# A change to a kernel

A Trainium2 kernel in raw Bass. Each change is traced through the code before it is run; then its result is given, and at the end why.

## The inputs

From the reference program:

~~~python
kernel_name = 'mk_conv_preact_d2_conv_nchw8_r2_1a1ac5'
~~~

The reference program's inputs, by name, type and shape:

~~~text
x: float32 [2, 8, 256, 512]
L0_conv_Wq: float32 [8, 256, 256]
L0_conv_bq: float32 [8, 256]
L0_conv_q_conv_w: float32 [8, 8, 1, 7]
L0_conv_q_conv_b: float32 [8]
L0_conv_Wk: float32 [8, 256, 256]
L0_conv_bk: float32 [8, 256]
L0_conv_k_conv_w: float32 [8, 8, 1, 7]
L0_conv_k_conv_b: float32 [8]
L0_conv_Wv: float32 [8, 256, 256]
L0_conv_bv: float32 [8, 256]
L0_conv_v_conv_w: float32 [8, 8, 1, 7]
L0_conv_v_conv_b: float32 [8]
L0_conv_Wo: float32 [8, 256, 256]
L0_conv_bo: float32 [8, 256]
L0_conv_o_conv_w: float32 [8, 8, 1, 1]
L0_conv_o_conv_b: float32 [8]
L1_conv_weight: float32 [8, 8, 3, 3]
L1_conv_bias: float32 [8]
~~~

## The kernel

This version passes the check below. Parts that the changes do not touch are left out, as marked.

~~~python
import math
from contextlib import ExitStack
import numpy as np
import concourse.bass as bass
from concourse import mybir
FP32 = mybir.dt.float32
BF16 = mybir.dt.bfloat16
ALU = mybir.AluOpType
ACT = mybir.ActivationFunctionType
AX = mybir.AxisListType
B, C, F, W = 2, 8, 256, 512
P = 128
HEADS = 8
DH = F // HEADS
GROUPS = 4
CPG = C // GROUPS
FH = F // P
# ... lines 18 to 26 left out
OR = KR - 3
# ... lines 28 to 47 left out
def sphere_plan():
    taps = sphere_taps()
    windows, polar, entries = [], [], []
    def add_entry(used):
        coef = np.zeros((3, 3, KR, OR))
        for slot, h, k in used:
# ... lines 54 to 85 left out
SPHERE_WINDOWS, SPHERE_POLAR, SPHERE_SIDE, SPHERE_CENTRE = sphere_plan()
# ... lines 87 to 106 left out
def rope_tables():
    inv = (np.float32(1.0) / np.float32(10000.0) ** (np.arange(0, DH, 2, dtype=np.float32) / np.float32(DH))).astype(np.float32)
# ... lines 109 to 111 left out
    sin = sin * np.where(np.arange(DH) % 2 == 0, -1.0, 1.0)[:, None]
    scale = 1.0 / math.sqrt(F)
    out = []
    for t in (cos, sin):
        t = np.tile(np.stack([t * scale, t], 1), (P // DH, 1, 1)).reshape(P, 2, 1, 2, WPAD // 2)
# ... lines 117 to 132 left out
    def sb(name, shape, dt=FP32):
        return ctx.enter_context(nc.sbuf_tensor(name, shape, dt))
    def ps(name, shape):
        return ctx.enter_context(nc.psum_tensor(name, shape, FP32))
    def sem(name):
        return ctx.enter_context(nc.semaphore(name))
    return sb, ps, sem
def used(n):
    return not isinstance(n, int) or n > 0
# ... lines 142 to 144 left out
def project(nc, T, Y, band, qk_bias, v_bias):
    with ExitStack() as ctx:
        sb, ps, sem = allocators(nc, ctx)
# ... lines 148 to 175 left out
        ones_set = sem("p_ones_set")
# ... lines 177 to 227 left out
        def _(act):
# ... lines 229 to 239 left out
            def high_part(i, cc):
                act.wait_ge(w_in[cc], 16 * (i + 1))
                act.wait_ge(acc_full[cc], 1 + i * B * WT)
                nc.scalar.activation(wh[cc][:], w[cc][:], ACT.Copy).then_inc(wh_done, 1)
            for cc in range(2):
                high_part(0, cc)
# ... lines 246 to 248 left out
            for k, (b, g) in enumerate(ORDER):
# ... lines 250 to 256 left out
                nc.scalar.activation(xh[:, t0:t0 + GT, :], x[:, t0:t0 + GT, :], ACT.Copy).then_inc(x_hi, 1)
# ... lines 258 to 260 left out
            for cc in range(2):
                load_bias(1, cc)
                high_part(1, cc)
            with act.Fori(2, C // 2) as i:
                for cc in range(2):
                    load_weights(i, cc)
                    load_bias(i, cc)
                    high_part(i, cc)
        @block.gpsimd
        def _(pool):
            nc.gpsimd.memset(ones[:], 1.0 / P).then_inc(ones_set, 1)
            nc.gpsimd.memset(zero[:], 0.0).then_inc(zero_set, 1)
            for i in range(C // 2):
                for cc in range(2):
                    pool.wait_ge(wh_done, 2 * i + cc + 1)
                    nc.gpsimd.tensor_tensor(wl[cc][:], w[cc][:], wh[cc][:], ALU.subtract).then_inc(w_split, 1)
                for k in range(EARLY + 2 * i, min(EARLY + 2 * i + 2, len(ORDER))):
# ... lines 278 to 282 left out
                    nc.gpsimd.tensor_tensor(xl[:, t0:t0 + GT, :], x[:, t0:t0 + GT, :], xh[:, t0:t0 + GT, :], ALU.subtract).then_inc(x_lo, 1)
        @block.vector
        def _(v):
# ... lines 286 to 296 left out
            nc.vector.tensor_tensor(dev[:], mv[:, :, 0], acc[WT - 1][:, 0, 0:B * GROUPS], ALU.subtract).then_inc(group_stats, 1)
# ... lines 298 to 308 left out
            def low_part(k):
                b, g = ORDER[k]
                t0 = (b * C + g * CPG) * FH
                v.wait_ge(x_hi, k + 1)
                nc.vector.tensor_tensor(xl[:, t0:t0 + GT, :], x[:, t0:t0 + GT, :], xh[:, t0:t0 + GT, :], ALU.subtract).then_inc(x_lo, 1)
# ... lines 314 to 317 left out
            for k in range(EARLY):
                low_part(k)
# ... lines 320 to 329 left out
        def _(pe):
            primed(pe, acc_full, 1)
            pe.wait_ge(ones_set, 1)
# ... lines 333 to 337 left out
            with pe.Fori(0, C // 2) as i:
                for cc in range(2):
                    pe.wait_ge(w_split, 2 * i + cc + 1)
                    for b in range(B):
                        pe.wait_ge(x_lo, i * 2 + b + 1)
                        for t in range(WT):
                            n = (i * 2 + cc) * B + b
                            pe.wait_ge(y_ready[t], 1 + n)
                            for half in range(2):
                                cols = slice(half * (QKV // 2), (half + 1) * (QKV // 2))
                                for fh in range(FH):
# ... lines 349 to 354 left out
                                    last = nc.tensor.matmul(out, lo, wh[cc][:, fh, cols], start=False, stop=fh == FH - 1)
                            last.then_inc(acc_full[cc], 1)
def convolve(nc, T, Y, QK, V, band, qk_bias, v_bias):
    with ExitStack() as ctx:
        sb, ps, sem = allocators(nc, ctx)
# ... lines 360 to 416 left out
        def _(sp):
# ... lines 418 to 421 left out
            def load_and_store(b, i):
                for j in range(RW):
# ... lines 424 to 428 left out
                    elif used(i):
# ... lines 430 to 456 left out
        def _(v):
# ... lines 458 to 484 left out
            def low(r, x):
                v.wait_ge(hi_done, item(r, x) + 1)
                v.wait_ge(lo_stored[x], START + 16 * OI * (r - LEAD))
                nc.vector.tensor_tensor(flat(lo[x]), values(r, x), flat(hi[x]), ALU.subtract).then_inc(lo_done, 1)
# ... lines 489 to 534 left out
                    with pool.Fori(first, first + 2) as r:
                        products(r, tables)
                else:
                    for r in range(first, first + 2):
                        products(r, tables)
        @block.scalar
        def _(act):
            LAST = ROUNDS + LEAD - 1
            primed(act, [v_read] + hi_stored + lo_stored, START)
            act.dma_start(cos[:], T["cos"]).then_inc(tables_in, 16)
            act.dma_start(sin[:], T["sin"]).then_inc(tables_in, 16)
            def windows(r, js):
                for j in js:
                    s = j % SLOTS
                    act.wait_ge(acc_full, START + r * RW + j + 1)
                    act.wait_ge(v_stored[j % LOADED], START + 16 * uses(r, j, LOADED))
                    nc.scalar.activation(vout[j % LOADED][:], acc_v[s][0:C * OW, 0:F], ACT.Identity, bias=v_bias[:]).then_inc(v_read, 1)
            def take(r, x, done):
                act.wait_ge(qk_read, START + done)
                act.wait_ge(lo_done, START + item(r, x) - 1)
                nc.scalar.activation(straight[x][:].rearrange("p o k w -> p (o k w)"),
                                     qk[:, bass.ds(((r - LEAD) >> 1) & 1, 1), bass.ds((r & 1) * (2 * OI) + x * OI, OI)].rearrange("p a o k w -> p (a o k w)"),
                                     ACT.Copy).then_inc(item_taken, 1)
            def store(r, x, part, parts, stored):
                b, half, o = ((r - LEAD) >> 2) & 1, ((r - LEAD) >> 1) & 1, (r & 1) * (2 * OI) + x * OI
                for m in range(OI):
                    act.dma_start(QK[bass.ds(b, 1), bass.ds(o + m, 1), part, :, :, bass.ds(half * CW, CW)].rearrange("a o k (f p) w -> p (a o k f) w", p=P),
                                  parts[x][:, m]).then_inc(stored[x], 16)
            def high(r, x):
                act.wait_ge(rope_done, START + item(r, x) + 1)
                act.wait_ge(hi_stored[x], START + 16 * OI * (r - LEAD))
                nc.scalar.activation(flat(hi[x]), values(r, x), ACT.Copy).then_inc(hi_done, 1)
            def store_high(r, x):
                act.wait_ge(hi_done, item(r, x) + 1)
                store(r, x, 0, hi, hi_stored)
            def store_low(r, x):
                act.wait_ge(lo_done, START + item(r, x) + 1)
                store(r, x, 1, lo, lo_stored)
            def full_round(r, done, first=False, convolving=True):
                if convolving:
                    windows(r, range(0, 4))
                if not first:
                    high(r - 1, 1)
                if taken(r, 1):
                    take(r, 1, done)
                if not first:
                    store_high(r - 1, 1)
                    store_low(r - 1, 1)
                if convolving:
                    windows(r, range(4, 10))
                high(r, 0)
                if convolving:
                    windows(r, range(10, RW))
                if convolving:
                    take(r + 1, 0, done + RW)
                store_high(r, 0)
                store_low(r, 0)
            with act.Fori(0, LEAD) as r:
                windows(r, range(RW))
            take(LEAD, 0, LEAD * RW)
            full_round(LEAD, LEAD * RW, first=True)
            with act.Fori(LEAD + 1, ROUNDS) as r:
                full_round(r, r * RW)
            for r in range(ROUNDS, ROUNDS + LEAD):
                full_round(r, ROUNDS * RW, convolving=False)
            high(LAST, 1)
            store_high(LAST, 1)
            store_low(LAST, 1)
            for s in range(2):
                act.wait_ge(hi_stored[s], START + 16 * OI * ROUNDS)
                act.wait_ge(lo_stored[s], START + 16 * OI * ROUNDS)
def attend(nc, T, QK, V, Z, mixing):
    with ExitStack() as ctx:
        sb, ps, sem = allocators(nc, ctx)
        wmix, bmix, group, slot, side, centre, w_side, w_centre = mixing
        QT = W // P
        STEPS = HEADS * QT
        CHANNELS = 2
        UNITS = B * CHANNELS
        ITERATIONS = C // CHANNELS
# ... lines 615 to 622 stand in the diff
        q = [sb(f"a_q{u}", [SHIFTED, HEADS, W], BF16) for u in range(UNITS)]
        k = [sb(f"a_k{u}", [SHIFTED, HEADS, W], BF16) for u in range(UNITS)]
        v = [sb(f"a_v{s}", [P, QT, F]) for s in range(2)]
        vp = [sb(f"a_vp{s}", [P, QT * HEADS, DV + DH], BF16) for s in range(2)]
        wo = [sb(f"a_wo{s}", [P, FH, F]) for s in range(CHANNELS)]
        bo = [sb(f"a_bo{s}", [P, FH]) for s in range(CHANNELS)]
# ... lines 629 to 637 stand in the diff
        row = [ps(f"a_row{s}", [P, W]) for s in range(2)]
        col = [ps(f"a_col{s}", [P, W]) for s in range(2)]
        mix = [ps(f"a_mix{s}", [P, QT, DV]) for s in range(2)]
        turned = ps("a_turned", [2 * HEADS, W])
        out = ps("a_out", [P, W])
        const_in = sem("a_const_in")
        wzero = sem("a_wzero")
# ... lines 645 to 650 stand in the diff
        wo_in = [sem(f"a_wo_in{s}") for s in range(CHANNELS)]
        v_hi = sem("a_v_hi")
        v_lo = sem("a_v_lo")
        row_full = sem("a_row_full")
        max_done = sem("a_max_done")
        max_hi = sem("a_max_hi")
        max_split = sem("a_max_split")
        max_turned = sem("a_max_turned")
# ... lines 659 to 668 stand in the diff
        out_full = sem("a_out_full")
# ... lines 670 to 679 stand in the diff
        assert TAIL + 2 * 2 * FH + 2 < BODY
        def pipeline(engine, ops):
            at = [[f for p, f in ops if p == t] for t in range(2 * BODY)]
            for t in range(BODY):
                for f in at[t]:
                    f(0)
            with engine.Fori(0, ITERATIONS - 1) as i:
                for t in range(BODY):
                    for f in at[BODY + t]:
                        f(i)
                    for f in at[t]:
                        f(i + 1)
            for t in range(BODY, 2 * BODY):
                for f in at[t]:
                    f(ITERATIONS - 1)
        def steps(first, emit, kinds=range(QT)):
            return [(STEPS * u + first + t, lambda i, u=u, t=t: emit(i, u, t // QT, t % QT))
                    for u in range(UNITS) for t in range(STEPS) if t % QT in kinds]
        def heads(first, emit):
            return [(STEPS * u + first + QT * h, lambda i, u=u, h=h: emit(i, u, h)) for u in range(UNITS) for h in range(HEADS)]
        def units(first, emit):
            return [(STEPS * u + first, lambda i, u=u: emit(i, u)) for u in range(UNITS)]
        def tails(first, emit, kinds=range(2 * FH)):
            return [(STEPS * u + first + 2 * j, lambda i, u=u, j=j: emit(i, u, j)) for u in range(UNITS) for j in kinds]
        block = ctx.enter_context(nc.Block())
        @block.sync
        def _(sp):
            sp.dma_start(ident[:], T["ident"]).then_inc(const_in, 16)
            def load(i):
                for u in range(UNITS):
                    s, c, unit = u % B, CHANNELS * i + u // B, UNITS * i + u
                    if used(unit - UNITS + 1):
                        sp.wait_ge(col_full, STEPS * (unit - UNITS + 1))
                    src = QK[s, bass.ds(c, 1), :, :, :, 0:W].rearrange("a p k (h d) w -> p k (a d) h w", d=DH)
                    for r, (qpart, kpart) in enumerate(((0, 0), (0, 1), (1, 0))):
                        sp.dma_start(q[u][r * DH:(r + 1) * DH], src[qpart, 0]).then_inc(qk_in[u], 16)
# ... lines 716 to 721 stand in the diff
                            sp.wait_ge(out_kept, 2 * FH * (unit - UNITS + 1))
                        sp.dma_start(wo[u // B][:], T["w_o"][bass.ds(c, 1)].rearrange("a (h p) f -> p (a h) f", p=P)).then_inc(wo_in[u // B], 16)
                        sp.dma_start(bo[u // B][:], T["b_o"][bass.ds(c, 1)].rearrange("a p h -> p (a h)")).then_inc(wo_in[u // B], 16)
            load(0)
            sp.wait_ge(wzero, 1)
            for r in range(KR):
                sp.dma_start(wmix[r * C:(r + 1) * C, r * C:(r + 1) * C], T["w_mix"]).then_inc(mixing_in, 16)
            sp.dma_start(bmix[:], T["b_mix"].rearrange("(a c) n -> a c n", a=1).broadcast_to([KR, C, 1])).then_inc(mixing_in, 16)
            sp.dma_start(group[:], T["same_group"]).then_inc(mixing_in, 16)
            sp.dma_start(slot[:], T["slot"]).then_inc(mixing_in, 16)
            for kx in range(3):
                for ky in range(3):
                    to = w_centre if kx == 1 else w_side
                    p0 = (ky if kx == 1 else kx // 2 * 3 + ky) * KR
                    sp.dma_start(to[p0:p0 + KR], T["w_sphere"][kx, ky:ky + 1].broadcast_to([KR, C, C])).then_inc(mixing_in, 16)
            sp.dma_start(side[:], T["side"]).then_inc(mixing_in, 16)
            sp.dma_start(centre[:], T["centre"]).then_inc(mixing_in, 16)
            with sp.Fori(1, ITERATIONS) as i:
                load(i)
            sp.wait_ge(mixing_in, 16 * (KR + 2 + 3 + 9))
        @block.tensor
# ... lines 743 to 749 stand in the diff
                    pe.wait_ge(qk_in[u], 16 * QK_LOADS * (i + 1))
                if used(step - 1):
                    pe.wait_ge(max_done, step - 1)
                nc.tensor.matmul(row[qt % 2][:], q[u][0:KROWS, h, qt * P:(qt + 1) * P], k[u][0:KROWS, h, :],
                                 start=True, stop=True).then_inc(row_full, 1)
            def turn_max(i, u):
                unit = UNITS * i + u
                pe.wait_ge(max_split, unit + 1)
                if used(unit):
                    pe.wait_ge(max_kept, unit)
                for qt in range(QT):
                    last = nc.tensor.matmul(turned[:, qt * P:(qt + 1) * P], maxparts[u][:, :, qt], ident16[:], start=True, stop=True)
                last.then_inc(max_turned, 1)
# ... lines 763 to 768 stand in the diff
                nc.tensor.matmul(col[kt % 2][:], k[u][:, h, kt * P:(kt + 1) * P], q[u][:, h, :],
                                 start=True, stop=True).then_inc(col_full, 1)
            def mix_step(i, u, h, qt):
                head = HEADS * (UNITS * i + u) + h
# ... lines 773 to 790 stand in the diff
                    pe.wait_ge(normed, HEADS * (unit + 1))
                if used(2 * FH * unit + j):
                    pe.wait_ge(out_kept, 2 * FH * unit + j)
                if j < FH:
                    for qt in range(QT):
                        last = nc.tensor.transpose(out[:, qt * P:(qt + 1) * P], o[u % 2][:, qt, j * P:(j + 1) * P], ident[:])
                else:
                    fo = j - FH
                    if fo == 0:
                        pe.wait_ge(wo_in[u // B], 32 * (i + 1))
                    for fh in range(FH):
                        last = nc.tensor.matmul(out[:], wo[u // B][:, fh, fo * P:(fo + 1) * P], oT[:, fh, :],
                                                start=fh == 0, stop=fh == FH - 1)
                last.then_inc(out_full, 1)
            pipeline(pe, units(SPLIT + 1, turn_max) + steps(EXP, col_scores) + steps(0, row_scores) + steps(MIX, mix_step)
                     + tails(TAIL, tail))
        @block.vector
# ... lines 808 to 817 stand in the diff
                nc.vector.reduce_max(negmax[u][:, QT * h + qt:QT * h + qt + 1], row[qt % 2][:], AX.X, negate=True).then_inc(max_done, 1)
            def split_max(i, u):
                unit = UNITS * i + u
                high, low = (maxparts[u][:, n * HEADS:(n + 1) * HEADS, :].rearrange("p h t -> p (h t)") for n in range(2))
                ve.wait_ge(max_done, STEPS * (unit + 1))
# ... lines 823 to 837 stand in the diff
            def norm(i, u, h):
                unit, head = UNITS * i + u, HEADS * (UNITS * i + u) + h
                if h == 0 and used(unit - 1):
                    ve.wait_ge(out_full, 2 * FH * (unit - 2) + FH)
# ... lines 842 to 858 stand in the diff
                nc.scalar.activation(maxrows[u][:], turned[:], ACT.Copy).then_inc(max_kept, 1)
            def load_max(i, u):
                act.wait_ge(max_kept, UNITS * i + u + 1)
# ... lines 862 to 879 stand in the diff
                if j < FH:
                    nc.scalar.activation(oT[:, j, :], out[:], ACT.Copy).then_inc(out_kept, 1)
                else:
                    if used(unit):
                        act.wait_ge(z_stored[j - FH], 16 * unit)
                    nc.scalar.activation(z[j - FH][:], out[:], ACT.Identity, bias=bo[u // B][:, j - FH:j - FH + 1]).then_inc(out_kept, 1)
            def store_z(i, u, j):
                unit, fo = UNITS * i + u, j - FH
                act.wait_ge(out_kept, 2 * FH * unit + j + 1)
# ... lines 889 to 914 stand in the diff
        wmix, bmix, group, slot, side, centre, w_side, w_centre = mixing
        NB = F // KR
        U = 4
        TURNS = NB // 2 // U
        START = 2 * U
        z = [sb(f"r_z{s}", [P, 2, W]) for s in range(U)]
        x = [sb(f"r_x{s}", [P, 2, W]) for s in range(U)]
        x1 = [sb(f"r_x1{s}", [P, 2, NEAR + W + NEAR]) for s in range(U)]
        stats = sb("r_stats", [P, B, NB, 6])
        mv = sb("r_mv", [P, B, 2])
        small = sb("r_small", [P, 8, B])
        out = sb("r_out", [P, B, 2])
        l_side = sb("r_l_side", [P, C, P])
        l_centre = sb("r_l_centre", [P, C, P])
        acc = [ps(f"r_acc{s}", [P, W]) for s in range(4)]
        made = [ps(f"r_made{s}", [P, CHUNK * OR]) for s in range(2)]
        sums = ps("r_sums", [P, 2, B])
        KS = 2 * 3 * KR
        KC = 3 * KR
        z_in = [sem(f"r_z_in{s}") for s in range(U)]
        x_in = [sem(f"r_x_in{s}") for s in range(U)]
        acc_full = sem("r_acc_full")
        x1_ready = sem("r_x1_ready")
        wrapped = sem("r_wrapped")
        stats_done = sem("r_stats_done")
        x1_stored = [sem(f"r_x1_stored{s}") for s in range(U)]
        l_ready = sem("r_l_ready")
        made_full = sem("r_made_full")
        mat_hi = sem("r_mat_hi")
        mat_lo = sem("r_mat_lo")
        aggregated = sem("r_aggregated")
        summed = sem("r_summed")
        dve = sem("r_dve")
        std_ready = sem("r_std_ready")
        s_stored = sem("r_s_stored")
        block = ctx.enter_context(nc.Block())
        def pairs(engine):
            for b in range(B):
                with engine.Fori(0, TURNS) as i:
                    for s in range(U):
                        yield b, i, s, (b * TURNS + i) * U + s
        def matrices(b, i, s, n, emit):
            for e in range(2):
                emit(e, 2 * s + e, b * TURNS + i, 2 * n + e)
        def of_channel(mat, o, chunk):
            return mat[:, bass.ds(chunk * CHUNK, CHUNK), o::C].rearrange("p e h -> p (e h)")
        assert CHUNKS == B * TURNS and 2 * U == C
        @block.sync
        def _(sp):
            for b, i, s, n in pairs(sp):
                rows = bass.ds((i * U + s) * 2 * KR, 2 * KR)
                sp.wait_ge(acc_full, START + 2 * (n - U) + 2)
                sp.dma_start(z[s][:], Z[b, rows].rearrange("(t h) c w -> (h c) t w", t=2)).then_inc(z_in[s], 16)
                sp.wait_ge(x1_ready, START + 2 * (n - U) + 2)
                for t in range(2):
                    sp.dma_start(x[s][:, t, :], T["x"][b, :, bass.ds(((i * U + s) * 2 + t) * KR, KR)].rearrange("c h w -> h c w")).then_inc(x_in[s], 16)
        @block.tensor
        def _(pe):
            primed(pe, [acc_full], START)
            pe.wait_ge(l_ready, 2 * C)
            def make(e, o, chunk, k):
                pe.wait_ge(mat_lo, START + k - 1)
                cols = bass.ds(chunk * (CHUNK * OR), CHUNK * OR)
                nc.tensor.matmul(made[e][:], l_side[0:KS, o, :], side[0:KS, cols],
                                 start=True, stop=False)
                nc.tensor.matmul(made[e][:], l_centre[0:KC, o, :], centre[0:KC, cols],
                                 start=False, stop=True).then_inc(made_full, 1)
            for b, i, s, n in pairs(pe):
                pe.wait_ge(z_in[s], 16 * (b * TURNS + i + 1))
                pe.wait_ge(x1_ready, START + 2 * (n - 2) + 2)
                for t in range(2):
                    nc.tensor.matmul(acc[s % 2 * 2 + t][:], wmix[:], z[s][:, t, :], start=True, stop=True).then_inc(acc_full, 1)
                matrices(b, i, s, n, make)
            pe.wait_ge(aggregated, B)
            nc.tensor.matmul(sums[:, 0, :], group[:], mv[:, :, 0], start=True, stop=True)
            nc.tensor.matmul(sums[:, 1, :], group[:], mv[:, :, 1], start=True, stop=False).then_inc(summed, 1)
            pe.wait_ge(dve, 3)
            nc.tensor.matmul(sums[:, 1, :], group[:], small[:, 2, :], start=False, stop=True).then_inc(summed, 1)
        @block.vector
        def _(v):
# ... lines 995 to 1000 left out
            def low(e, o, chunk, k):
                v.wait_ge(mat_hi, k + 1)
                nc.vector.tensor_tensor(of_channel(mat_l, o, chunk), made[e][:],
                                        of_channel(mat_h, o, chunk), ALU.subtract).then_inc(mat_lo, 1)
# ... lines 1005 to 1021 left out
            nc.vector.tensor_tensor(small[:, 1, :], mv[:, :, 0], sums[:, 0, :], ALU.subtract).then_inc(dve, 1)
# ... lines 1023 to 1031 left out
        def _(act):
            primed(act, x1_stored, START)
            def high(e, o, chunk, k):
                act.wait_ge(made_full, k + 1)
                nc.scalar.activation(of_channel(mat_h, o, chunk), made[e][:], ACT.Copy).then_inc(mat_hi, 1)
            for b, i, s, n in pairs(act):
                act.wait_ge(x1_ready, START + 2 * n + 2)
                nc.scalar.activation(x1[s][:, :, 0:NEAR], x1[s][:, :, W:W + NEAR], ACT.Copy).then_inc(wrapped, 1)
                nc.scalar.activation(x1[s][:, :, NEAR + W:], x1[s][:, :, NEAR:2 * NEAR], ACT.Copy).then_inc(wrapped, 1)
# ... lines 1041 to 1051 left out
def sphere(nc, T, X1, XP, S, mat_h, mat_l, out):
    with ExitStack() as ctx:
        sb, ps, sem = allocators(nc, ctx)
# ... lines 1055 to 1057 left out
        norm = sb("s_norm", [P, B, 2])
# ... lines 1059 to 1105 left out
        NW = len(SPHERE_WINDOWS)
# ... lines 1107 to 1110 left out
        def _(sp):
            sp.dma_start(bias[:], T["b_sphere"].rearrange("(a c) n -> a c n", a=1).broadcast_to([OR, C, 1])).then_inc(consts_in, 16)
            sp.dma_start(norm[:], S).then_inc(consts_in, 16)
# ... lines 1114 to 1122 left out
            for at, h0, n, r0, shifts, e0 in windows(sp):
                load_window(at, 0, r0, shifts)
                if used(at):
# ... lines 1126 to 1128 left out
            last = (NW - 1, SPHERE_WINDOWS[-1][0], OR)
            for at, h0, n, tiles, before, e0 in polar_blocks():
                load_residual(last[0], 1, *last[1:])
                load_residual(at, 0, h0, n)
                last = (at, h0, n)
            load_residual(last[0], 1, *last[1:])
# ... lines 1135 to 1147 left out
        def _(act):
            act.wait_ge(consts_in, 16 * NCONST)
            def normalise(step, b, source, cols):
                act.wait_ge(xl_done[b], step)
                nc.scalar.activation(xn[b][:, 0:cols], source, ACT.Identity, bias=norm[:, b, 1:2],
                                     scale=norm[:, b, 0:1]).then_inc(xn_done[b], 1)
                act.wait_ge(xn_done[b], step + 1)
                act.wait_ge(acc_full[b], step)
                nc.scalar.activation(xh[b][:, 0:cols], xn[b][:, 0:cols], ACT.Copy).then_inc(xh_done[b], 1)
# ... lines 1157 to 1159 left out
            for at, h0, n, r0, shifts, e0 in windows(act):
                cols = span(shifts)[1]
                for b in range(B):
                    act.wait_ge(raw_in[b], 16 * (at + 1))
                    normalise(at, b, raw[b][:, 0:cols], cols)
                    if used(at):
                        store(at - 1, b, h0 - OR, OR)
            last = (NW - 1, SPHERE_WINDOWS[-1][0], OR)
            act.wait_ge(polar_in, 16 * len(list(polar_loads())))
            for at, h0, n, tiles, before, e0 in polar_blocks():
                for t in range(before, before + tiles):
                    for b in range(B):
                        normalise(NW + t, b, polar[:, t, b, :], W + 1)
                        if t == before:
                            store(last[0], b, *last[1:])
                last = (at, h0, n)
            for b in range(B):
                store(last[0], b, *last[1:])
# ... lines 1178 to 1180 left out
        def _(v):
            v.wait_ge(consts_in, 16 * NCONST)
            def low(step, b, cols):
                v.wait_ge(xh_done[b], step + 1)
                nc.vector.tensor_tensor(xl[b][:, 0:cols], xn[b][:, 0:cols], xh[b][:, 0:cols], ALU.subtract).then_inc(xl_done[b], 1)
            def finish(at, steps, b, n):
                v.wait_ge(acc_full[b], steps)
# ... lines 1188 to 1191 left out
            for at, h0, n, r0, shifts, e0 in windows(v):
                low(at, 0, span(shifts)[1])
                if used(at):
# ... lines 1195 to 1197 left out
            last = (NW - 1, NW, OR)
            for at, h0, n, tiles, before, e0 in polar_blocks():
                for t in range(before, before + tiles):
                    low(NW + t, 0, W + 1)
                    if t == before:
                        finish(last[0], last[1], 1, last[2])
                    low(NW + t, 1, W + 1)
                last = (at, NW + before + tiles, n)
                finish(at, last[1], 0, n)
            finish(last[0], last[1], 1, last[2])
        @block.tensor
        def _(pe):
# ... lines 1210 to 1215 left out
            for at, h0, n, r0, shifts, e0 in windows(pe):
                for b in range(B):
                    pe.wait_ge(xl_done[b], at + 1)
                    pe.wait_ge(y_ready[b], at)
                    for j, s in enumerate(shifts):
                        last = products(b, e0 + j, s - min(shifts), j == 0, j == len(shifts) - 1)
                    last.then_inc(acc_full[b], 1)
            for at, h0, n, tiles, before, e0 in polar_blocks():
                for t in range(tiles):
                    for b in range(B):
# ... lines 1226 to 1228 left out
                        for d in range(2):
                            last = products(b, e0 + 2 * t + d, d, t == d == 0, t == tiles - 1 and d == 1)
                        last.then_inc(acc_full[b], 1)
# ... lines 1232 to 1240 left out
    S = dram("S", (P, B, 2))
    with ExitStack() as ctx:
        sb, _, _ = allocators(nc, ctx)
# ... lines 1244 to 1249 left out
        sb, _, _ = allocators(nc, ctx)
# ... lines 1251 to 1293 left out
~~~

## The check

Each version is built for the chip and then run in the instruction-level simulator with its race detector on. The run must end, and the outputs must be finite and agree with the reference within bounds. A version can fail by a data race, a semaphore race, a deadlock, NaN or inf, wrong values, a read of memory that it has not written, or a refusal by the build. The simulator fills memory that was never written with NaN and refuses most reads of bytes that still belong to an earlier tile. The race detector takes semaphore waits and drains, with what follows from them, as order. Queue order serves between TensorE's matmuls and transposes, except in the row-tile case below; on another engine it does not order a compute instruction's write after an earlier compute instruction's read, whatever the distance. It also counts as data races, when nothing orders them, two engines on one PSUM bank and 32-partition quadrant, reads included; two matmuls from different row tiles of one tiling mode into one bank and quadrant; and two Pool instructions in which different Q7 cores both read or both write the same 16 partitions, the cores being counted from each operand's start partition. A wait on an engine's compute instruction covers its earlier compute instructions. Most reads of SBUF or PSUM bytes last written under another tensor's name are refused, padding included.

## Change 1, to the kernel above

~~~diff
--- before.py
+++ after.py
@@ -615,8 +615,8 @@
         DV = DH + 1
         KROWS = 3 * DH
         SHIFTED = KROWS + 2
-        PROBS = 2
-        PARTS = 4
+        PROBS = 4
+        SPLITS = 3
         ident = sb("a_ident", [P, P])
         ident16 = sb("a_ident16", [P, P], BF16)
         o = [sb(f"a_o{s}", [P, QT, F]) for s in range(2)]
@@ -629,9 +629,10 @@
         negmax = [sb(f"a_negmax{u}", [P, STEPS]) for u in range(UNITS)]
         maxparts = [sb(f"a_maxparts{u}", [P, 2 * HEADS, QT], BF16) for u in range(UNITS)]
         maxrows = [sb(f"a_maxrows{u}", [2 * HEADS, W], BF16) for u in range(UNITS)]
+        vf = [sb(f"a_vf{s}", [P, HEADS, DV]) for s in range(2)]
         prob = [sb(f"a_prob{s}", [P, QT, W]) for s in range(PROBS)]
-        ph = [sb(f"a_ph{s}", [P, QT, W], BF16) for s in range(PARTS)]
-        pl = [sb(f"a_pl{s}", [P, QT, W], BF16) for s in range(PARTS)]
+        ph = [prob[s][:].bitcast(BF16).rearrange("p k (w t) -> p k w t", t=2)[:, :, :, 1] for s in range(PROBS)]
+        pl = [sb(f"a_pl{s}", [P, SPLITS, W], BF16) for s in range(PROBS)]
         inverse = [sb(f"a_inverse{s}", [P, QT]) for s in range(2)]
         oT = sb("a_oT", [P, FH, W])
         z = [sb(f"a_z{s}", [P, W]) for s in range(FH)]
@@ -645,6 +646,7 @@
         mixing_in = sem("a_mixing_in")
         ident16_set = sem("a_ident16_set")
         ones_set = sem("a_ones_set")
+        keys_set = sem("a_keys_set")
         qk_in = [sem(f"a_qk_in{u}") for u in range(UNITS)]
         max_in = [sem(f"a_max_in{u}") for u in range(UNITS)]
         v_in = [sem(f"a_v_in{s}") for s in range(2)]
@@ -659,10 +661,8 @@
         max_kept = sem("a_max_kept")
         col_full = sem("a_col_full")
         exp_done = sem("a_exp_done")
-        hi_act = sem("a_hi_act")
-        hi_dve = sem("a_hi_dve")
-        lo_dve = sem("a_lo_dve")
         lo_pool = sem("a_lo_pool")
+        v_full = sem("a_v_full")
         mixed = sem("a_mixed")
         inverted = sem("a_inverted")
         normed = sem("a_normed")
@@ -670,10 +670,9 @@
         out_kept = sem("a_out_kept")
         z_stored = [sem(f"a_z_stored{s}") for s in range(FH)]
         QK_LOADS = 6
-        HI_ACT, LO_DVE, LO_POOL = 3, 1, 3
         SPLIT = STEPS
         EXP = STEPS + 7
-        MIX = EXP + 2 * QT + 1
+        MIX = EXP + 2 * QT
         NORM = MIX + QT
         TAIL = NORM + (HEADS - 1) * QT + 3
         BODY = UNITS * STEPS
@@ -716,6 +715,7 @@
                         sp.dma_start(k[u][r * DH:(r + 1) * DH], src[kpart, 1]).then_inc(qk_in[u], 16)
                     if used(unit - 1):
                         sp.wait_ge(v_lo, unit - 1)
+                        sp.wait_ge(v_full, unit - 1)
                     sp.dma_start(v[u % 2][:], V[s, bass.ds(c, 1), 0:W].rearrange("a (t p) f -> p (a t) f", p=P)).then_inc(v_in[u % 2], 16)
                     if s == B - 1:
                         if used(unit - UNITS + 1):
@@ -743,7 +743,6 @@
         def _(pe):
             pe.wait_ge(const_in, 16)
             pe.wait_ge(ident16_set, 1)
-            pe.wait_ge(ones_set, UNITS)
             def row_scores(i, u, h, qt):
                 step = BODY * i + STEPS * u + QT * h + qt
                 if h == 0 and qt == 0:
@@ -763,6 +762,7 @@
             def col_scores(i, u, h, kt):
                 step = BODY * i + STEPS * u + QT * h + kt
                 if h == 0 and kt == 0:
+                    pe.wait_ge(keys_set, UNITS)
                     pe.wait_ge(max_in[u], 16 * (i + 1))
                 if used(step - 1):
                     pe.wait_ge(exp_done, step - 1)
@@ -773,18 +773,20 @@
                 if qt == 0:
                     if h == 0:
                         pe.wait_ge(v_lo, UNITS * i + u + 1)
-                    pe.wait_ge(lo_dve, LO_DVE * (head + 1))
-                    pe.wait_ge(lo_pool, LO_POOL * (head + 1))
+                        pe.wait_ge(v_full, UNITS * i + u + 1)
+                    pe.wait_ge(lo_pool, SPLITS * (head + 1))
+                    pe.wait_ge(exp_done, QT * (head + 1))
                     if used(head - 1):
                         pe.wait_ge(normed, head - 1)
                 at = slice(qt * P, (qt + 1) * P)
-                for kt in range(QT):
+                for kt in range(SPLITS):
                     vpart = vp[u % 2][:, kt * HEADS + h, :]
-                    nc.tensor.matmul(mix[h % 2][:, qt, :], ph[h % PARTS][:, kt, at], vpart[:, 0:DV], start=kt == 0, stop=False)
-                    nc.tensor.matmul(mix[h % 2][:, qt, 0:DH], ph[h % PARTS][:, kt, at], vpart[:, DV:], start=False, stop=False)
-                    last = nc.tensor.matmul(mix[h % 2][:, qt, :], pl[h % PARTS][:, kt, at], vpart[:, 0:DV],
-                                            start=False, stop=kt == QT - 1)
-                last.then_inc(mixed, 1)
+                    nc.tensor.matmul(mix[h % 2][:, qt, :], ph[h % PROBS][:, kt, at], vpart[:, 0:DV], start=kt == 0, stop=False)
+                    nc.tensor.matmul(mix[h % 2][:, qt, 0:DH], ph[h % PROBS][:, kt, at], vpart[:, DV:], start=False, stop=False)
+                    nc.tensor.matmul(mix[h % 2][:, qt, :], pl[h % PROBS][:, kt, at], vpart[:, 0:DV], start=False, stop=False)
+                    nc.tensor.matmul(mix[h % 2][:, qt, 0:DH], pl[h % PROBS][:, kt, at], vpart[:, DV:], start=False, stop=False)
+                nc.tensor.matmul(mix[h % 2][:, qt, :], prob[h % PROBS][:, SPLITS, at], vf[u % 2][:, h, :],
+                                 start=False, stop=True).then_inc(mixed, 1)
             def tail(i, u, j):
                 unit = UNITS * i + u
                 if j == 0:
@@ -808,10 +810,9 @@
         def _(ve):
             ve.wait_ge(const_in, 16)
             nc.vector.tensor_copy(ident16[:], ident[:]).then_inc(ident16_set, 1)
-            for u in range(UNITS):
-                nc.vector.memset(k[u][KROWS:SHIFTED], 1.0).then_inc(ones_set, 1)
             for s in range(2):
                 nc.vector.memset(vp[s][:, :, DH:DV], 1.0).then_inc(ones_set, 1)
+                nc.vector.memset(vf[s][:, :, DH:DV], 1.0).then_inc(ones_set, 1)
             def row_max(i, u, h, qt):
                 step = BODY * i + STEPS * u + QT * h + qt
                 ve.wait_ge(row_full, step + 1)
@@ -823,15 +824,6 @@
                 nc.vector.tensor_copy(high, negmax[u][:]).then_inc(max_hi, 1)
                 ve.wait_ge(max_hi, unit + 1)
                 nc.vector.tensor_tensor(low, negmax[u][:], high, ALU.subtract).then_inc(max_split, 1)
-            def high_part(i, u, h, kt):
-                head = HEADS * (UNITS * i + u) + h
-                ve.wait_ge(exp_done, QT * head + kt + 1)
-                nc.vector.tensor_copy(ph[h % PARTS][:, kt, :], prob[h % PROBS][:, kt, :]).then_inc(hi_dve, 1)
-            def low_part(i, u, h, kt):
-                head = HEADS * (UNITS * i + u) + h
-                ve.wait_ge(hi_act, HI_ACT * head + kt + 1)
-                nc.vector.tensor_tensor(pl[h % PARTS][:, kt, :], prob[h % PROBS][:, kt, :], ph[h % PARTS][:, kt, :],
-                                        ALU.subtract).then_inc(lo_dve, 1)
             def invert(i, u, h):
                 ve.wait_ge(mixed, QT * (HEADS * (UNITS * i + u) + h + 1))
                 nc.vector.reciprocal(inverse[h % 2][:].unsqueeze(2), mix[h % 2][:, :, DH:DV]).then_inc(inverted, 1)
@@ -842,17 +834,17 @@
                 ve.wait_ge(inverted, head + 1)
                 nc.vector.tensor_tensor(o[u % 2][:, :, h * DH:(h + 1) * DH], mix[h % 2][:, :, 0:DH],
                                         inverse[h % 2][:].unsqueeze(2).broadcast_to([P, QT, DH]), ALU.mult).then_inc(normed, 1)
-            pipeline(ve, steps(0, row_max) + units(SPLIT, split_max) + steps(EXP + 1, high_part, kinds=(3,))
-                     + steps(EXP + 2, low_part, kinds=(0,)) + heads(NORM, invert) + heads(NORM + 1, norm))
+            pipeline(ve, steps(0, row_max) + units(SPLIT, split_max) + heads(NORM, invert) + heads(NORM + 1, norm))
         @block.scalar
         def _(act):
-            act.wait_ge(ones_set, UNITS + 2)
+            act.wait_ge(ones_set, 4)
             def v_high(i, u):
                 unit = UNITS * i + u
                 act.wait_ge(v_in[u % 2], 16 * (UNITS // 2 * i + u // 2 + 1))
                 if used(unit - 1):
                     act.wait_ge(mixed, STEPS * (unit - 1))
                 nc.scalar.activation(vp[u % 2][:, :, 0:DH], v[u % 2][:].rearrange("p t (h d) -> p (t h) d", d=DH), ACT.Copy).then_inc(v_hi, 1)
+                nc.scalar.activation(vf[u % 2][:, :, 0:DH], v[u % 2][:, SPLITS, :].rearrange("p (h d) -> p h d", d=DH), ACT.Copy).then_inc(v_full, 1)
             def keep_max(i, u):
                 unit = UNITS * i + u
                 act.wait_ge(max_turned, unit + 1)
@@ -862,18 +854,10 @@
                 act.dma_start(q[u][KROWS:SHIFTED], maxrows[u][:]).then_inc(max_in[u], 16)
             def exp(i, u, h, kt):
                 head = HEADS * (UNITS * i + u) + h
-                if kt == 0:
-                    if used(head - PROBS + 1):
-                        act.wait_ge(lo_dve, LO_DVE * (head - PROBS + 1))
-                        act.wait_ge(lo_pool, LO_POOL * (head - PROBS + 1))
-                    if used(head - PARTS + 1):
-                        act.wait_ge(mixed, QT * (head - PARTS + 1))
+                if kt == 0 and used(head - PROBS + 1):
+                    act.wait_ge(mixed, QT * (head - PROBS + 1))
                 act.wait_ge(col_full, QT * head + kt + 1)
                 nc.scalar.activation(prob[h % PROBS][:, kt, :], col[kt % 2][:], ACT.Exp).then_inc(exp_done, 1)
-            def high_part(i, u, h, kt):
-                head = HEADS * (UNITS * i + u) + h
-                act.wait_ge(exp_done, QT * head + kt + 1)
-                nc.scalar.activation(ph[h % PARTS][:, kt, :], prob[h % PROBS][:, kt, :], ACT.Copy).then_inc(hi_act, 1)
             def keep_out(i, u, j):
                 unit = UNITS * i + u
                 act.wait_ge(out_full, 2 * FH * unit + j + 1)
@@ -889,26 +873,28 @@
                 act.dma_start(Z[u % B, fo * P:(fo + 1) * P, bass.ds(CHANNELS * i + u // B, 1)].rearrange("f a w -> f (a w)"),
                               z[fo][:]).then_inc(z_stored[fo], 16)
             pipeline(act, units(SPLIT + 2, keep_max) + units(SPLIT + 3, load_max) + units(EXP - 2, v_high) + steps(EXP, exp)
-                     + steps(EXP + 1, high_part, kinds=(0, 1, 2))
                      + tails(TAIL + 1, keep_out) + tails(TAIL + 2, store_z, kinds=range(FH, 2 * FH)))
             for fo in range(FH):
                 act.wait_ge(z_stored[fo], 16 * B * C)
         @block.gpsimd
         def _(pool):
             nc.gpsimd.memset(wmix[:], 0.0).then_inc(wzero, 1)
+            pool.wait_ge(wzero, 1)
+            for u in range(UNITS):
+                if u:
+                    pool.wait_ge(keys_set, u)
+                nc.gpsimd.memset(k[u][KROWS:SHIFTED], 1.0).then_inc(keys_set, 1)
+            pool.wait_ge(keys_set, UNITS)
             def v_low(i, u):
                 pool.wait_ge(v_hi, UNITS * i + u + 1)
                 nc.gpsimd.tensor_tensor(vp[u % 2][:, :, DV:], v[u % 2][:].rearrange("p t (h d) -> p (t h) d", d=DH),
                                         vp[u % 2][:, :, 0:DH], ALU.subtract).then_inc(v_lo, 1)
             def low_part(i, u, h, kt):
                 head = HEADS * (UNITS * i + u) + h
-                if kt < HI_ACT:
-                    pool.wait_ge(hi_act, HI_ACT * head + kt + 1)
-                else:
-                    pool.wait_ge(hi_dve, head + 1)
-                nc.gpsimd.tensor_tensor(pl[h % PARTS][:, kt, :], prob[h % PROBS][:, kt, :], ph[h % PARTS][:, kt, :],
+                pool.wait_ge(exp_done, QT * head + kt + 1)
+                nc.gpsimd.tensor_tensor(pl[h % PROBS][:, kt, :], prob[h % PROBS][:, kt, :], ph[h % PROBS][:, kt, :],
                                         ALU.subtract).then_inc(lo_pool, 1)
-            pipeline(pool, units(EXP - 1, v_low) + steps(EXP + 2, low_part, kinds=(1, 2, 3)))
+            pipeline(pool, units(EXP - 1, v_low) + steps(EXP + 1, low_part, kinds=range(SPLITS)))
 def residual(nc, T, Z, X1, S, mixing, mat_h, mat_l):
     with ExitStack() as ctx:
         sb, ps, sem = allocators(nc, ctx)
~~~

### Trace

1. Hunks in order.
 - Constants: PROBS 2→4, PARTS removed, SPLITS=3.
 - Buffers: `vf` x2 (fp32 [P,8,33]) is new. `prob` goes to four slots. `ph` becomes a bf16 view of the odd halves of `prob`. `pl` becomes [P,3,512] x4.
 - Semaphores: `keys_set` and `v_full` added; `hi_act`, `hi_dve`, `lo_dve` removed.
 - Schedule: MIX goes from EXP+9 to EXP+8; NORM and TAIL follow.
 - sync: extra wait on `v_full`.
 - tensor: `ones_set` wait dropped, `keys_set` wait in `col_scores`, `mix_step` rewritten.
 - vector: `k` memsets and both split ops removed, `vf` ones added.
 - scalar: `ones_set` 4, `vf` copy, new exp wait, `high_part` removed.
 - gpsimd: `k` memsets with chained waits; `low_part` covers kt 0..2.

2. Space. Four `prob` slots add 2×8192 = 16384 bytes per partition; the four old `ph` release 4×4096 = 16384. `pl` falls from 16384 to 12288, and `vf` adds 2×1056 = 2112. The net is −1984. PSUM tensors stay at eight, and semaphores fall by one.

3. Is the `ph` view legal and does it hold the right half? `prob[s][:].bitcast(BF16)` turns 512 fp32 into 1024 bf16, and index 1 of the pair is the upper half of a little-endian word, which is the value truncated to bf16. It starts 2 bytes in with step 2; the Trainium skill's SBUF page asks only for element alignment, so 2 bytes past a word is fine for bf16. Dim 0 still steps one row. The bytes belong to `a_prob` and are written by exp as fp32 under that name, so no unwritten bytes are read.

4. Numbers. Truncation leaves a remainder below 2^-7 of the value, and `pl` rounds it to bf16, leaving about 2^-16. The products are ph·vh, ph·vl, pl·vh and now pl·vl. The kt=3 block uses `prob[...][:, SPLITS, at]` against `vf`, both fp32. Column 32 is 1.0 in `vp` and in `vf`, so the denominator sums all four blocks. kt=3 appears nowhere else, so nothing is counted twice. The remaining operand question is dtype mixing inside a matmul: each one has both operands bf16 or both fp32.

5. PSUM flags. `start=kt == 0` falls on the first matmul of each qt. It clears the bits of the whole bank, but earlier qt columns of that bank are finished. That first matmul writes all 33 columns, so the narrower DH writes and the final fp32 one accumulate on set bits. `mix` takes 4×33×4 = 528 bytes, inside one bank.

6. Is `prob` reused too early? For head 4, kt 0, ACT waits `mixed` ≥ 4·(4−3) = 4, so head 0 is done. For head 127 it waits 496, which is heads 0..123, and slot 3 was last used by head 123. Pool's reads of the old slot are covered because PE waited `lo_pool` ≥ 3·(head+1) before mixing. `mixed` now sits on the last matmul of each qt, and a wait on it covers the earlier ones.

7. Is `pl` overwritten under PE? Pool waits `exp_done` ≥ 4·head+kt+1; that exp follows ACT's wait on `mixed` for head−4. The chain PE → ACT → Pool gives the order.

8. Does PE have its data? `mix_step` at qt 0 waits `lo_pool` 3·(head+1) and `exp_done` 4·(head+1), which covers kt 3 that no split touches. The removed `lo_dve`, `hi_dve` and `hi_act` waits guarded buffers now replaced or covered by these two.

9. `vf` and `v`. DVE issues vp0, vf0, vp1, vf1, making `ones_set` 4, which ACT awaits before writing columns 0..31. PE waits `v_full` ≥ unit+1, and through ACT inherits the ones column. For unit 2 ACT waits `mixed` ≥ 32, so unit 0 is finished with `vf[0]`; units 0 and 1 use fresh slots. Sync reloads `v[u % 2]` for unit 2 only after `v_lo` ≥ 1 and `v_full` ≥ 1: both readers of unit 0 are done.

10. The key rows. `k[u][KROWS:SHIFTED]` is partitions 96–97, while DMA writes rows 0–95 in three 32-row blocks, so they are disjoint. Does dropping PE's opening wait expose them? `row_scores` reads `k[u][0:KROWS]` only, and `col_scores`, which reads all 98, waits `keys_set` ≥ 4 at its first use. The rows are set once and never overwritten.

11. Pool cores. A memset from partition 96 is done by core 0, whereas `wmix` at 96 is done by core 6. `pool.wait_ge(wzero, 1)` stands between them. The four key memsets are all core 0 and are also chained by `keys_set` 1, 2, 3. Before `v_low`, where core 6 owns 96–111, stands `pool.wait_ge(keys_set, UNITS)`. The skill's GPSIMD page warns that consecutive Pool instructions are no barrier; each change of core mapping here has a wait.

12. Deadlock, with STEPS=32, EXP=39, MIX=47, NORM=51, TAIL=82.
 - PE mix of head h sits at t=47+4h and needs exp at 42+4h and Pool ops at 40..42+4h. By then PE has issued `col_scores` through step 4h+8, more than the 4h+3 needed.
 - exp of head h at 39+4h needs the mix of head h−4, whose last step is at 34+4h.
 - mix of head h needs norm of head h−2, at 44+4h on DVE. The `row_max` ops before it need row scores PE has already issued.
 - `v_high` of unit u at 32u+37 needs unit u−2 mixed at 32u+14.
 - The tail of unit 0 at 82 needs norm of head 7 at 80, which needs `invert` at 79 and the mix at 78.
 - The assert gives 82+8+2 = 92 < 128.
 No cycle appears. Sync's `load(0)` for unit 2 waits on unit 0's `v_full`, which needs only unit 0's own load, ones and ACT order. `wzero` and `keys_set` come from Pool before its pipeline and depend on nothing in sync.

13. Remaining edges. `mix[h % 2]` is rewritten only after `normed` ≥ head−1, so DVE's reads of that bank finish first. `col` reuse still waits `exp_done` ≥ step−1. Each new semaphore is incremented only by compute instructions of one engine, so no wait can be met by competing increments. The `low_part` operands are fp32 minus bf16 into bf16 in SBUF, with no PSUM on Pool.

14. Weighing. The riskiest new access is the `prob` bytes shared by ACT's rewrite, Pool's split and PE's strided `ph` reads; `act.wait_ge(mixed, QT * (head - PROBS + 1))` closes it, together with PE's `lo_pool` and `exp_done` waits. The residual doubt is builder treatment of the strided bitcast view as a matmul operand, against which no printed line speaks. The forecast is that the version passes.

Verdict before the run: it passes the check (chance of passing: 87 in 100).

### Result

The version passed the check. It also gave the right result on a Trainium2 chip.

## Why change 1 passed

A near version failed with a data race:

~~~text
RaceCondition: Serialization hazard (Pool instruction with Q7 core 6 writing SBUF partitions 96-111 then Pool instruction with Q7 core 0 writing SBUF partitions 96-111): the earlier instruction is Pool instruction #52 and engine Pool is only synchronized with Pool instructions through #51 when the current instruction issues; two Q7 cores both reading, or both writing, the same 16 SBUF partitions at the same time can corrupt data and hang the Pool engine (seen on trn2 hardware). Make the Pool engine wait for the earlier instruction's completion before it issues the current one.
Earlier instruction:
[cut]
~~~

From that version to this one:

~~~diff
--- before.py
+++ after.py
@@ -716,4 +716,5 @@
                     if used(unit - 1):
                         sp.wait_ge(v_lo, unit - 1)
+                        sp.wait_ge(v_full, unit - 1)
                     sp.dma_start(v[u % 2][:], V[s, bass.ds(c, 1), 0:W].rearrange("a (t p) f -> p (a t) f", p=P)).then_inc(v_in[u % 2], 16)
                     if s == B - 1:
@@ -784,4 +785,5 @@
                     nc.tensor.matmul(mix[h % 2][:, qt, 0:DH], ph[h % PROBS][:, kt, at], vpart[:, DV:], start=False, stop=False)
                     nc.tensor.matmul(mix[h % 2][:, qt, :], pl[h % PROBS][:, kt, at], vpart[:, 0:DV], start=False, stop=False)
+                    nc.tensor.matmul(mix[h % 2][:, qt, 0:DH], pl[h % PROBS][:, kt, at], vpart[:, DV:], start=False, stop=False)
                 nc.tensor.matmul(mix[h % 2][:, qt, :], prob[h % PROBS][:, SPLITS, at], vf[u % 2][:, h, :],
                                  start=False, stop=True).then_inc(mixed, 1)
@@ -878,6 +880,10 @@
         def _(pool):
             nc.gpsimd.memset(wmix[:], 0.0).then_inc(wzero, 1)
+            pool.wait_ge(wzero, 1)
             for u in range(UNITS):
+                if u:
+                    pool.wait_ge(keys_set, u)
                 nc.gpsimd.memset(k[u][KROWS:SHIFTED], 1.0).then_inc(keys_set, 1)
+            pool.wait_ge(keys_set, UNITS)
             def v_low(i, u):
                 pool.wait_ge(v_hi, UNITS * i + u + 1)
~~~

The change moves the key-row memsets from the Vector engine to Pool. `nc.gpsimd.memset(wmix[:], 0.0)` starts at partition 0, so core 6 writes partitions 96-111. `k[u][KROWS:SHIFTED]` starts at 96, so core 0 writes there. The operands are different buffers, but the checker's rule is about two Q7 cores both writing the same 16 partitions at once.

The near version has the same memsets with no Pool waits. Its message names core 6, then core 0, both writing 96-111; the pair is likely the `wmix` memset and a key memset, as the instructions' text is cut. The added `pool.wait_ge(wzero, 1)` orders that pair.

`pool.wait_ge(keys_set, UNITS)` orders the return to core 6 in the Pool tensor ops that follow; their hazard without it was not run. The waits between key memsets join instructions that are all on core 0. The rule comes from the message. The Trainium skill's GPSIMD page agrees that consecutive Pool instructions are no barrier between cores, and that completion gates only what waits on the semaphore.

The reuse of `prob` is held by `act.wait_ge(mixed, QT * (head - PROBS + 1))`.

The trace in hindsight. Step 11 decided the case: it found core 6 and core 0 on partitions 96-111 and named the waits that the near version lacks.

Step 12 is wrong that `v_full` for unit 0 "needs only unit 0's own load, ones and ACT order". On ACT `keep_max` at 34 comes before `v_high` at 37 and needs `turn_max` at 33. That follows unit 1's first `row_scores` at 32 on PE, so unit 1's q and k loads are needed too. Sync issues those before unit 2's wait, so no cycle follows.

The other numbers recount: −1984 bytes, 496, 14 + 32u, 92 < 128. The pass settles the doubt in step 14 about the strided bitcast operand for build, simulator and chip.

To carry over. When memsets on a partial partition range move to Pool, count the Q7 cores from each operand's start partition, and check for a completion wait or an explicit drain between any two Pool instructions in which different cores both read or both write the same 16 partitions, even in different buffers.
